# A change to a kernel

A Trainium2 kernel in raw Bass. Each change is traced through the code before it is run; then its result is given, and at the end why.

## The inputs

From the reference program:

~~~python
kernel_name = 'mk_perceiver_d4_seqx_r8_1b890d'
~~~

The reference program's inputs, by name, type and shape:

~~~text
x: float32 [1, 64, 128]
ctx_768: float32 [1, 6272, 96]
mask_BxS_bf1: bool [1, 64]
mask_BxS2_bf1: bool [1, 6272]
L0_xattn_Wq: float32 [128, 128]
L0_xattn_bq: float32 [128]
L0_xattn_Wk: float32 [96, 128]
L0_xattn_bk: float32 [128]
L0_xattn_Wv: float32 [96, 128]
L0_xattn_bv: float32 [128]
L0_xattn_Wo: float32 [128, 128]
L0_xattn_bo: float32 [128]
L0_xattn_ln_gamma: float32 [128]
L0_xattn_ln_beta: float32 [128]
L0_attn_ln0_g: float32 [128]
L0_attn_ln0_b: float32 [128]
L0_attn_ln1_g: float32 [128]
L0_attn_ln1_b: float32 [128]
L0_attn_time_decay: float32 [128]
L0_attn_time_first: float32 [128]
L0_attn_tm_k: float32 [128]
L0_attn_tm_v: float32 [128]
L0_attn_tm_r: float32 [128]
L0_attn_Wk: float32 [128, 128]
L0_attn_Wv: float32 [128, 128]
L0_attn_Wr: float32 [128, 128]
L0_attn_Wo: float32 [128, 128]
L0_attn_cm_k: float32 [128]
L0_attn_cm_r: float32 [128]
L0_attn_Wck: float32 [128, 512]
L0_attn_Wcv: float32 [512, 128]
L0_attn_Wcr: float32 [128, 128]
L0_ffn_w_router: float32 [128, 8]
L0_ffn_w1: float32 [8, 128, 512]
L0_ffn_b1: float32 [8, 512]
L0_ffn_w2: float32 [8, 512, 128]
L0_ffn_b2: float32 [8, 128]
L1_xattn_Wq: float32 [128, 128]
L1_xattn_bq: float32 [128]
L1_xattn_Wk: float32 [128, 96]
L1_xattn_bk: float32 [128]
L1_xattn_Wv: float32 [128, 96]
L1_xattn_bv: float32 [128]
L1_xattn_Wo: float32 [128, 128]
L1_xattn_bo: float32 [128]
L1_attn_w_qkv: float32 [128, 192]
L1_attn_w_o: float32 [128, 128]
L1_ffn_clip_x: float32 [1]
L1_ffn_clip_down: float32 [1]
L1_ffn_w_gate: float32 [352, 128]
L1_ffn_w_up: float32 [352, 128]
L1_ffn_w_down: float32 [128, 352]
L2_xattn_Wq: float32 [128, 128]
L2_xattn_Wk: float32 [96, 128]
L2_xattn_Wv: float32 [96, 128]
L2_xattn_W_film_in: float32 [128, 256]
L2_xattn_b_film_in: float32 [256]
L2_xattn_W_film_out: float32 [128, 256]
L2_xattn_b_film_out: float32 [256]
L2_xattn_g_norm_in: float32 [128]
L2_xattn_b_norm_in: float32 [128]
L2_xattn_g_norm_out: float32 [128]
L2_xattn_b_norm_out: float32 [128]
L2_xattn_g_ffn: float32 [128]
L2_xattn_b_ffn: float32 [128]
L2_xattn_W1: float32 [128, 512]
L2_xattn_b1: float32 [512]
L2_xattn_W2: float32 [512, 128]
L2_xattn_b2: float32 [128]
L2_xattn_log_dt: float32 [128]
L2_xattn_A_re: float32 [128, 64]
L2_xattn_A_im: float32 [128, 64]
L2_xattn_C_re: float32 [128, 64]
L2_xattn_C_im: float32 [128, 64]
L2_xattn_D_skip: float32 [128]
L2_xattn_mod_gate: float32 []
L2_attn_w_q: float32 [128, 128]
L2_attn_b_q: float32 [128]
L2_attn_w_k: float32 [128, 128]
L2_attn_b_k: float32 [128]
L2_attn_w_v: float32 [128, 128]
L2_attn_b_v: float32 [128]
L2_attn_w_o: float32 [128, 128]
L2_attn_b_o: float32 [128]
L2_ffn_in_proj_w: float32 [384, 128]
L2_ffn_in_proj_b: float32 [384]
L2_ffn_out_proj_w: float32 [128, 128]
L2_ffn_out_proj_b: float32 [128]
L2_ffn_ln1_g: float32 [128]
L2_ffn_ln1_b: float32 [128]
L2_ffn_ln2_g: float32 [128]
L2_ffn_ln2_b: float32 [128]
L2_ffn_w_group: float32 [128, 4]
L2_ffn_b_group: float32 [4]
L2_ffn_w_expert: float32 [4, 128, 2]
L2_ffn_b_expert: float32 [4, 2]
L2_ffn_w1: float32 [8, 128, 256]
L2_ffn_b1: float32 [8, 256]
L2_ffn_w2: float32 [8, 256, 128]
L2_ffn_b2: float32 [8, 128]
L3_xattn_Wq: float32 [128, 128]
L3_xattn_bq: float32 [128]
L3_xattn_Wkv: float32 [256, 96]
L3_xattn_bkv: float32 [256]
L3_xattn_Wo: float32 [128, 128]
L3_xattn_bo: float32 [128]
L3_attn_w_dec_attn: float32 [128, 128]
L3_attn_w_out: float32 [128, 256]
L3_attn_b_out: float32 [128]
L3_ffn_Wfc_s: float32 [128, 512]
L3_ffn_bfc_s: float32 [512]
L3_ffn_Wproj_s: float32 [512, 128]
L3_ffn_bproj_s: float32 [128]
L3_ffn_Wr: float32 [128, 8]
L3_ffn_Wfc: float32 [8, 128, 512]
L3_ffn_bfc: float32 [8, 512]
L3_ffn_Wproj: float32 [8, 512, 128]
L3_ffn_bproj: float32 [8, 128]
~~~

## The kernel

This version passes the check below. Parts that the changes do not touch are left out, as marked.

~~~python
from contextlib import ExitStack
from itertools import count, islice
import concourse.bass as bass
from concourse import mybir
import numpy as np
F32 = mybir.dt.float32
BF16 = mybir.dt.bfloat16
F16 = mybir.dt.float16
I32 = mybir.dt.int32
U8 = mybir.dt.uint8
ACT = mybir.ActivationFunctionType
ALU = mybir.AluOpType
# ... lines 13 to 19 left out
KEYS = 6272
# ... lines 21 to 24 left out
SUPER = 896
SUPERS = KEYS // SUPER
# ... lines 27 to 93 left out
    return sum(cols for _, _, cols in PACKS[pack])
# ... lines 95 to 123 left out
class Memory:
    def __init__(self, nc, ctx, dram):
# ... lines 126 to 138 left out
        self.ctx_top = sb("ctx_top", [CTX + 1, SUPERS + 1])
# ... lines 140 to 174 left out
        at, _, cols = column("rows", name)
# ... lines 176 to 200 left out
    for _ in range(count):
        mem.nc.tensor.matmul(mem.psum[:, 2, 0:512], mem.ones[:, :], spread(mem.ones[:, :], 1, [128, 4, 128]),
                             start=True, stop=True)
def pool_value_ones(mem, event):
    pool = mem.nc.gpsimd
    mem.pool_step(pool.memset(mem.values[:, KT_TILES * TILE_VALUES:], 0.0))
    pool.memset(mem.value_pairs[:, :, 2 * DH:PAIR], 1.0).then_inc(event, 1)
class EarlyValues:
    def __init__(self, mem, pack):
        self.mem, self.pack = mem, pack
        self.projected, self.copied = mem.sem(f"{pack}_early_projected"), mem.sem(f"{pack}_early_copied")
        self.units_projected = self.units_copied = 0
    def tiles(self, unit):
        first = unit // 2 * TPS + unit % 2 * 4
        tiles = range(first, first + (3 if unit % 2 else 4))
        return tiles, self.mem.psum[:, 5 + unit % 2, 0:len(tiles) * C]
    def pe(self, pe, count):
        for unit in range(self.units_projected, self.units_projected + count):
            tiles, bank = self.tiles(unit)
            if unit == 0:
                pe.wait_ge(self.mem.loaded[self.pack], 16)
                pe.wait_ge(self.mem.ones_row, 2)
            if unit >= 2:
                pe.wait_ge(self.copied, unit - 1)
            for i, t in enumerate(tiles):
                last = self.mem.nc.tensor.matmul(
                    bank[:, i * C:(i + 1) * C], self.mem.ctx_t[0:CTX + 1, t * 128:(t + 1) * 128],
                    self.mem.w(self.pack, "Wv"), start=True, stop=True)
            last.then_inc(self.projected, 1)
        self.units_projected += count
    def act(self, act, count):
        for unit in range(self.units_copied, self.units_copied + count):
            tiles, bank = self.tiles(unit)
            act.wait_ge(self.projected, unit + 1)
            self.mem.nc.scalar.activation(
                self.mem.value_pairs[:, tiles[0] * PAIRS:(tiles[-1] + 1) * PAIRS, 0:2 * DH],
                bank.rearrange("p (n r) -> p n r", r=2 * DH), ACT.Identity).then_inc(self.copied, 1)
        self.units_copied += count
def load_pack(mem, sp, pack):
    sp.dma_start(mem.packs[pack][:, :], mem.dram[pack]).then_inc(mem.loaded[pack], 16)
def load_later(mem, sp):
    for pack in ["l0a", "l0f"]:
        load_pack(mem, sp, pack)
    sp.dma_start(mem.experts[:, 0:width("experts0")], mem.dram["experts0"]).then_inc(mem.loaded["experts0"], 16)
    for pack in ["l1x", "l1a", "l1f", "l3f"]:
        load_pack(mem, sp, pack)
def stage_load(mem):
    nc, dram = mem.nc, mem.dram
    constants_set = mem.sem("constants_set")
    with nc.Block(no_gpsimd_drain=True) as block:
        @block.sync
        def _(sp):
            sp.dma_start(mem.x[:, :], dram["x"]).then_inc(mem.loaded["x"], 16)
            sp.dma_start(mem.packs["l0x"][:, 0:3 * C], dram["l0x"][:, 0:3 * C]).then_inc(mem.loaded["l0x"], 16)
            sp.dma_start(mem.packs["consts"][:, 0:CONSTS_FIRST], dram["consts"][:, 0:CONSTS_FIRST])\
                .then_inc(mem.loaded["consts_first"], 16)
            sp.dma_start(mem.rows[:, 0:C], dram["rows"][:, 0:C].to_broadcast([T, C]))\
                .then_inc(mem.loaded["rows_first"], 16)
            load_context(mem, sp)
        @block.vector
        def _(dve):
            nc.vector.memset(mem.ones[:, :], 1.0).then_inc(constants_set, 1)
            nc.vector.memset(mem.minus_half[:, :], -0.5).then_inc(constants_set, 1)
            ones_row(mem, nc.vector, 0)
            dve.wait_ge(constants_set, 2)
        @block.gpsimd
        def _(pool):
            ones_row(mem, nc.gpsimd, 1)
        @block.tensor
        def _(pe):
            pe.wait_ge(constants_set, 1)
            warm(mem, pe, WARMING)
def stage_first_attention(mem):
    nc = mem.nc
    pe_done, act_done, dve_done, pool_done = mem.pe_done, mem.act_done, mem.dve_done, mem.pool_done
    step = mem.dve_step
    pack = "l0x"
    ps = mem.psum
    ident = mem.w("consts", "ident")
    four_heads = mem.w("consts", "four_heads")
    NUMERATOR_BANK, DEN_BANK, Y_BANK, O_BANK = 1, 2, 0, 3
    RING, PROBS = 2, 4
# ... lines 283 to 289 stand in the diff
    act_done.stage("Q_stack")
    pe_done.stage("xnT", "Qp", "QT", "key_bound", "own", "projected")
    dve_done.stage("var", "xn", "xnT", "q_sum", "Qn", "QT", "Q_parts", "bounds", "key_gain", "weighed",
                   "OT", "out_var", "x")
    pool_done.stage("rstd", "q_rsqrt", "out_rstd")
    def sem(name):
        return mem.sem(f"{pack}_{name}")
    keys_projected, high_ready, low_ready = sem("keys_projected"), sem("high_ready"), sem("low_ready")
    stacked = [sem(f"stacked{b}") for b in range(len(BATCHES))]
    rows_ready, turned, queries_stacked, first_stacked = (
        sem("rows_ready"), sem("turned"), sem("queries_stacked"), sem("first_stacked"))
    def stacked_with(u):
        return stacked[next(b for b, (lo, hi) in enumerate(BATCHES) if lo <= u < hi)], 16 * len(OF_SYNC[0] if u == 0 else blocks)
    values_projected, values_copied = sem("values_projected"), sem("values_copied")
    scores_ready, probs_ready = sem("scores_ready"), sem("probs_ready")
    pv_done = sem("pv_done")
    squares_ready, norms_ready = sem("squares_ready"), sem("norms_ready")
    key_rsqrt_ready, scales_ready = sem("key_rsqrt_ready"), sem("scales_ready")
    def tiles_of(u):
        return slice(u * TPS, (u + 1) * TPS)
    stack = mem.wide[:, :].bitcast(F16).rearrange("p (u g k) -> p u g k", u=SUPERS, g=G)
    parts_of_keys = mem.experts[:, 0:KEYS].bitcast(F16).rearrange("p (u n k) -> p u n k", u=SUPERS, n=2)
    probs = mem.ring[:, 0:PROBS * H * T].rearrange("p (b n) -> p b n", b=PROBS)
    wo_halves = mem.w(pack, "Wo").rearrange("p (b n) -> p b n", b=2)
    own_head = mem.w("consts", "own_head").rearrange("p (a n) -> p a n", a=2)
    own_sum = mem.w("consts", "own_sum").rearrange("p (a n) -> p a n", a=2)
    with ExitStack() as local:
        def sb(name, shape, dt=F32):
            return local.enter_context(nc.sbuf_tensor(f"{pack}_{name}", shape, dt))
        keys_abs = sb("keys_abs", [CTX + 1, C])
        key_gain, exp_gain = sb("key_gain", [C, 1]), sb("exp_gain", [C, 1])
        bound, power, inverse = sb("bound", [C, 1]), sb("power", [C, 1]), sb("inverse", [C, 1])
        zeros16 = sb("zeros16", [1, 4 * T], BF16)
        xnT = sb("xnT", [C, T])
        QT = sb("QT", [C, T])
        Qbd = sb("Qbd", [C, HG, T])
        Q_high, Q_low = sb("Q_high", [C, HG * T], F16), sb("Q_low", [C, HG * T], F16)
        Q_stack = sb("Q_stack", [C, G, HG * T], F16)
        OT = sb("OT", [C, 2, T])
        weighed, rden = sb("weighed", [C, 2, 2, T]), sb("rden", [C, 2, T])
        residual = sb("residual", [T, C])
        Qp, Qn, sq = sb("Qp", [T, C]), sb("Qn", [T, C]), sb("sq", [T, C])
        q_sum, q_rsqrt = sb("q_sum", [T, 1]), sb("q_rsqrt", [T, 1])
        squares = mem.experts[:, KEYS:KEYS + 2 * SUPER].rearrange("p (n k) -> p n k", n=2)
        norm_rows = mem.experts[0:64, KEYS + 2 * SUPER:KEYS + 2 * SUPER + 512]            .rearrange("q (p t) -> q p t", t=4)
        key_sums, key_scale = sb("key_sums", [128, KT_TILES]), sb("key_scale", [128, KT_TILES])
        z, zn = sb("z", [T, C]), sb("zn", [T, C])
        with nc.Block(no_gpsimd_drain=True) as block:
            @block.sync
            def _(sp):
                sp.dma_start(mem.packs["consts"][:, CONSTS_FIRST:], mem.dram["consts"][:, CONSTS_FIRST:])\
                    .then_inc(mem.loaded["consts"], 16)
                sp.dma_start(mem.rows[:, C:], mem.dram["rows"][:, C:].to_broadcast([T, width("rows") - C]))\
                    .then_inc(mem.loaded["rows"], 16)
                sp.dma_start(mem.mask8[:, :], mem.dram["context_mask"]).then_inc(mem.loaded["mask"], 16)
                sp.dma_start(mem.packs["l0x"][:, 3 * C:], mem.dram["l0x"][:, 3 * C:])\
                    .then_inc(mem.loaded["l0x_rest"], 16)
                def turn_norms(u):
                    sp.wait_ge(rows_ready, u + 1)
                    for quarter, first, tiles in [(0, 0, 4), (1, 4, 3)]:
                        sp.dma_start(key_sums[:, u * TPS + first:u * TPS + first + tiles],
                                     norm_rows[32 * quarter:32 * quarter + 1, :, 0:tiles]).then_inc(turned, 16)
                def stack_keys(b):
                    lo, hi = BATCHES[b]
                    sp.wait_ge(high_ready, 2 * hi)
                    sp.wait_ge(low_ready, 2 * hi)
                    for g, block_row in OF_SYNC[b]:
                        sp.dma_start(stack[32 * block_row:32 * block_row + 32, lo:hi, g, :],
                                     parts_of_keys[32 * g:32 * g + 32, lo:hi, block_row % 2, :]).then_inc(stacked[b], 16)
                sp.wait_ge(*dve_done.at("Q_parts"))
                for g in range(G):
                    for block_row in range(2):
                        sp.dma_start(Q_stack[32 * block_row:32 * block_row + 32, g, :], Q_high[32 * g:32 * g + 32, :])\
                            .then_inc(queries_stacked, 16)
                turn_norms(0)
                stack_keys(0)
                turn_norms(1)
                stack_keys(1)
                turn_norms(2)
                stack_keys(2)
                turn_norms(3)
                stack_keys(3)
                turn_norms(4)
                turn_norms(5)
                stack_keys(4)
                turn_norms(6)
                for lo, _ in BATCHES:
                    sp.wait_ge(*stacked_with(lo))
                sp.wait_ge(first_stacked, 16 * len(OF_POOL))
                sp.wait_ge(turned, 32 * SUPERS)
                sp.wait_ge(norms_ready, SUPERS)
                load_later(mem, sp)
            @block.tensor
            def _(pe):
                def keys(n):
                    if n >= 2:
                        pe.wait_ge(low_ready, n - 1)
                        pe.wait_ge(squares_ready, n - 1)
                    nc.tensor.matmul(ps[:, 1 + n % 2, 0:HALF], mem.w(pack, "Wk"),
                                     mem.ctx_t[0:CTX + 1, n * HALF:(n + 1) * HALF], start=True, stop=True)\
                        .then_inc(keys_projected, 1)
                def values(u):
                    if u >= 2:
                        pe.wait_ge(values_copied, u - 1)
                    for j in range(TPS):
                        key = u * SUPER + j * 128
                        last = nc.tensor.matmul(ps[:, 4 + 2 * (u % 2) + j // 4, (j % 4) * C:(j % 4 + 1) * C],
                                                mem.ctx_t[0:CTX + 1, key:key + 128], mem.w(pack, "Wv"),
                                                start=True, stop=True)
                    last.then_inc(values_projected, 1)
                def norms(u):
                    pe.wait_ge(squares_ready, 2 * u + 2)
                    if u:
                        pe.wait_ge(rows_ready, u)
                    for quarter, first, tiles in [(0, 0, 4), (1, 4, 3)]:
                        last = nc.tensor.matmul(ps[32 * quarter:32 * quarter + 32, 0, 0:128 * tiles], mem.ones[:, 0:32],
                                                squares[:, u % 2, 128 * first:128 * (first + tiles)],
                                                start=True, stop=True)
                    last.then_inc(norms_ready, 1)
                warm(mem, pe, 2)
                pe.wait_ge(mem.loaded["consts_first"], 16)
                pe.wait_ge(*dve_done.at("xn"))
                nc.tensor.transpose(ps[0:C, 3, 0:T], mem.xn[:, :], ident[0:T, 0:T]).then_inc(*pe_done.mark("xnT"))
                pe.wait_ge(mem.loaded[pack], 16)
                pe.wait_ge(mem.ones_row, 2)
                pe.wait_ge(mem.loaded["ctx0"], 16)
                values(0)
                pe.wait_ge(*dve_done.at("xnT"))
                nc.tensor.matmul(ps[0:T, 3, 192:320], xnT[:, :], mem.w(pack, "Wq"), start=True, stop=True)\
                    .then_inc(*pe_done.mark("Qp"))
                values(1)
                pe.wait_ge(mem.loaded["ctx1"], 16)
                values(2)
                pe.wait_ge(*dve_done.at("Qn"))
                nc.tensor.transpose(ps[0:C, 3, 320:384], Qn[:, :], ident[0:T, 0:T]).then_inc(*pe_done.mark("QT"))
                keys(0)
                keys(1)
                values(3)
                norms(0)
                pe.wait_ge(mem.loaded["ctx2"], 16)
                values(4)
                pe.wait_ge(*dve_done.at("bounds"))
                nc.tensor.matmul(ps[:, 3, 64:192], mem.ones[0:CTX + 1, :], keys_abs[:, :], start=True, stop=True)\
                    .then_inc(*pe_done.mark("key_bound"))
                values(5)
                pe.wait_ge(mem.loaded["ctx3"], 16)
                values(6)
                keys(2)
                keys(3)
                norms(1)
                keys(4)
                pe.wait_ge(*act_done.at("Q_stack"))
                pe.wait_ge(queries_stacked, 16 * 2 * G)
                pe.wait_ge(values_copied, SUPERS)
                pe.wait_ge(mem.value_ones, 1)
                def scores(t):
                    u, j, pair = t // TPS, t % TPS, 2 * (t % RING)
                    pe.wait_ge(*stacked_with(u))
                    if t >= RING:
                        pe.wait_ge(probs_ready, t - RING + 1)
                    for g in range(G):
                        last = nc.tensor.matmul(ps[:, 4 + pair + g // 2, (g % 2) * 256:(g % 2 + 1) * 256],
                                                stack[0:STACK, u, g, j * 128:(j + 1) * 128],
                                                Q_stack[0:STACK, g, :], start=True, stop=True)
                    last.then_inc(scores_ready, 1)
                def weigh(t):
                    pe.wait_ge(probs_ready, t + 1)
                    for pair in range(PAIRS):
                        quarter, half, at = pair % 4, pair // 4, t * TILE_VALUES + pair * PAIR
# ... lines 459 to 463 left out
                def prepare(t):
                    for tile in (t, t + 1):
                        u, j = tile // TPS, tile % TPS
                        if j == 0 and u + 2 < SUPERS:
                            norms(u + 2)
                        if j in (2, 4) and u + AHEAD < SUPERS:
# ... lines 470 to 501 left out
            def _(act):
# ... lines 503 to 538 left out
                for t in range(KT_TILES):
# ... lines 540 to 550 left out
                    if j in (3, 5) and u + AHEAD < SUPERS:
                        square(2 * (u + AHEAD) + j // 4)
            @block.gpsimd
            def _(pool):
# ... lines 555 to 565 left out
                for u in range(SUPERS):
# ... lines 567 to 571 left out
            def _(dve):
# ... lines 573 to 636 left out
                step(v.tensor_reduce(mem.ctx_top[:, SUPERS:SUPERS + 1], mem.ctx_top[:, 0:SUPERS], AX_X, ALU.max))
                v.tensor_scalar(keys_abs[:, :], keys_abs[:, :], mem.ctx_top[:, SUPERS:SUPERS + 1], None, ALU.mult)\
# ... lines 639 to 661 left out
                for u in range(2, SUPERS):
# ... lines 663 to 732 left out
def stage_long_attention(mem, level):
# ... lines 734 to 743 left out
    HALVES = 2 * SUPERS
    STACK = 98
    BATCHES = [(0, 2), (2, 4), (4, 6), (6, 7)]
# ... lines 747 to 761 left out
    order += [p for u in range(2, SUPERS) for p in [("V", u), ("K", 2 * u), ("K", 2 * u + 1)]]
# ... lines 763 to 773 left out
    stacked = [sem(f"stacked{b}") for b in range(len(BATCHES))]
# ... lines 775 to 783 left out
    def stacked_with(u):
        return stacked[next(b for b, (lo, hi) in enumerate(BATCHES) if lo <= u < hi)], 16 * PER_BATCH
# ... lines 786 to 789 left out
    stack = mem.wide[:, :].bitcast(F16).rearrange("p (u g k) -> p u g k", u=SUPERS, g=G)
    parts_of_keys = mem.experts[:, 0:KEYS].bitcast(F16).rearrange("p (u n k) -> p u n k", u=SUPERS, n=2)
# ... lines 792 to 798 left out
    with ExitStack() as local:
# ... lines 800 to 826 left out
        with nc.Block(no_gpsimd_drain=True) as block:
            @block.sync
            def _(sp):
                for b, (lo, hi) in enumerate(BATCHES):
# ... lines 831 to 847 left out
            def _(pe):
# ... lines 849 to 880 left out
                nc.tensor.matmul(ps[:, 0, 320:321], keys_abs[:, :], mem.ctx_top[:, SUPERS:SUPERS + 1],
# ... lines 882 to 900 left out
                if ready < SUPERS:
                    pe.wait_ge(values_copied, SUPERS - ready)
# ... lines 903 to 2237 left out
def stage_topk_attention(mem):
# ... lines 2239 to 2265 left out
    with ExitStack() as local:
        def sb(name, shape, dt=F32):
            return local.enter_context(nc.sbuf_tensor("l2x_" + name, shape, dt))
        S = mem.wide[:, :].rearrange("p (r k) -> p r k", r=R)
        left = mem.values[:, 0:KEYS]
        ctx_tiles = mem.ring[:, :]
        zeros16 = sb("zeros16", [1, CHUNK], BF16)
        refuse = sb("refuse", [128, 128], BF16)
        not_chosen = mem.ring[:, 0:KEYS // 2].bitcast(BF16)
        token8 = sb("token8", [C, T], U8)
        token_mask = sb("token_mask", [C, T])
        zT, QT, Qbd = sb("zT", [C, T]), sb("QT", [C, T]), sb("Qbd", [C, H2, T])
        Q_ctx = sb("Q_ctx", [CTX + 2, H2 * T])
        state_kernel = StateKernel(mem, sb)
        candidates = sb("candidates", [128, CHUNKS, 8])
        best, best_exp = sb("best", [128, TOPK // 8, 8]), sb("best_exp", [128, TOPK // 8, 8])
        minus_max = sb("minus_max", [128, R])
        total, inverse = sb("total", [128, R]), sb("inverse", [128, R])
        pick = sb("pick", [128, R, 2 * T])
        turnedT = mem.values[:, 0:KT_TILES * T].rearrange("p (n t) -> p n t", t=T)
        pooled, pooledT, contextT = sb("pooled", [2 * T, CTX]), sb("pooledT", [CTX, T]), sb("contextT", [C, T])
        a, aT = sb("a", [T, C]), sb("aT", [C, T])
        spare = mem.experts[:, StateKernel.COLUMNS:]
        film, pre, hidden = (spare[:, n * 4 * T:(n + 1) * 4 * T].rearrange("p (n t) -> p n t", t=T) for n in range(3))
        padded = spare[:, 12 * T:14 * T - 1]
        products = mem.values[:, 0:T * T].rearrange("p (t l) -> p t l", l=T)
        mixed = sb("mixed", [C, T])
        x_mid, h, hT = sb("x_mid", [T, C]), sb("h", [T, C]), spare[:, 14 * T:15 * T]
        out = a
        with nc.Block(no_gpsimd_drain=True) as block:
            @block.sync
            def _(sp):
                for name in ["l2a", "l2f", "l3a"]:
                    load_pack(mem, sp, name)
                sp.dma_start(token8[:, :], mem.dram["token_mask"].to_broadcast([C, T])).then_inc(masks_loaded, 16)
                sp.wait_ge(remade, CHUNKS)
                sp.dma_start(ctx_tiles, mem.dram["ctx_tiles"]).then_inc(tiles_loaded, 16)
                sp.wait_ge(tiles_loaded, 16)
            @block.tensor
            def _(pe):
                def keep_on(count):
                    for _ in range(count):
                        nc.tensor.matmul(ps[:, 3, :], mem.ones[0:CTX + 1, :], mem.ctx_t[0:CTX + 1, 0:CHUNK],
                                         start=True, stop=True)
                keep_on(3)
                pe.wait_ge(*dve_done.at("z"))
                pe.wait_ge(mem.loaded["l2x"], 16)
                nc.tensor.transpose(ps[0:C, 0, 0:T], mem.xn[:, :], ident[0:T, 0:T]).then_inc(*pe_done.mark("zT"))
                pe.wait_ge(*dve_done.at("zT"))
                nc.tensor.matmul(ps[0:C, 0, 128:192], w("Wq"), zT[:, :], start=True, stop=True)\
                    .then_inc(*pe_done.mark("QT"))
                keep_on(1)
                pe.wait_ge(*dve_done.at("Qbd"))
                nc.tensor.matmul(ps[0:CTX, 0, 256:512], w("WkT"), Qbd[:, :, :], start=True, stop=True)\
                    .then_inc(*pe_done.mark("Q_ctx"))
                keep_on(1)
                pe.wait_ge(*dve_done.at("Q_ctx"))
                pe.wait_ge(mem.loaded["mask"], 32)
                for r in range(R):
                    for c in range(CHUNKS):
                        lo, hi = chunk_keys(c)
                        n = r * CHUNKS + c
                        if n >= 4:
                            pe.wait_ge(scores_copied, n - 3)
                        bank = ps[:, 4 + n % 4, 0:hi - lo]
                        nc.tensor.matmul(bank, Q_ctx[:, 128 * r:128 * r + 128], mem.ctx_t[:, lo:hi],
                                         start=True, stop=True).then_inc(scores_ready, 1)
                pe.wait_ge(*dve_done.at("a"))
                nc.tensor.transpose(ps[0:C, 0, 64:128], a[:, :], ident[0:T, 0:T]).then_inc(*pe_done.mark("aT"))
                pe.wait_ge(scores_copied, R * CHUNKS)
                for c in range(CHUNKS):
                    lo, hi = chunk_keys(c)
                    if c >= 4:
                        pe.wait_ge(weighed, c - 3)
                    pe.wait_ge(masked, next(n for n, (_, end) in enumerate(MASK_PIECES, 1) if c < end))
                    bank = ps[:, 4 + c % 4, 0:hi - lo]
                    nc.tensor.matmul(bank, refuse[:, :], not_chosen[:, lo:hi], start=True, stop=False)
                    nc.tensor.matmul(bank, Q_ctx[:, 0:128], mem.ctx_t[:, lo:hi], start=False, stop=True)\
                        .then_inc(remade, 1)
                pe.wait_ge(weighed, CHUNKS)
                for b in range(BLOCKS):
                    nc.tensor.matmul(ps[:, 1 + b, :], zeros16[:, 0:128], zeros16[:, :], start=True, stop=False)
# ... lines 2348 to 2354 stand in the diff
                    for t in range(KT_TILES):
                        at = t % TPB
                        if at == 0 and r == R - 1:
                            pe.wait_ge(kept, t // TPB + 1)
                        last = nc.tensor.matmul(ps[:, 1 + t // TPB, at * T:(at + 2) * T],
                                                S[:, r, t * 128:(t + 1) * 128], pick[:, r, :],
                                                start=False,
                                                stop=r == R - 1 and at == TPB - 1)
                        if r == R - 1 and at == TPB - 1:
                            last.then_inc(turned, 1)
                pe.wait_ge(tiles_loaded, 16)
                for t in range(KT_TILES):
                    if t % TPB == 0:
                        pe.wait_ge(turned_copied, t // TPB + 1)
                    side = slice((t % 2) * T, (t % 2 + 1) * T)
                    last = nc.tensor.matmul(ps[side, 0, 0:CTX], turnedT[:, t, :],
                                            ctx_tiles[:, t * CTX:(t + 1) * CTX],
                                            start=t < 2, stop=t >= KT_TILES - 2)
                last.then_inc(*pe_done.mark("pooled"))
                pe.wait_ge(*dve_done.at("pooled"))
                nc.tensor.matmul(ps[0:CTX, 1, 0:T], pooled[:, :], mem.w("consts", "both_halves"), start=True,
                                 stop=True)\
                    .then_inc(*pe_done.mark("pooledT"))
                pe.wait_ge(*dve_done.at("pooledT"))
                nc.tensor.matmul(ps[0:C, 0, 0:T], w("Wv"), pooledT[:, :], start=True, stop=True)\
                    .then_inc(*pe_done.mark("contextT"))
                pe.wait_ge(*dve_done.at("contextT"))
                for n in range(4):
                    half = slice((n % 2) * C, (n % 2 + 1) * C)
                    last = nc.tensor.matmul(ps[0:C, 4, n * T:(n + 1) * T],
                                            w(["W_film_in", "W_film_out"][n // 2])[:, half], contextT[:, :],
                                            start=True, stop=True)
                last.then_inc(*pe_done.mark("film"))
                pe.wait_ge(*dve_done.at("film_out"))
                nc.tensor.transpose(ps[0:T, 6, 0:C], mixed[:, :], ident).then_inc(*pe_done.mark("mixed"))
                pe.wait_ge(*dve_done.at("h"))
                nc.tensor.transpose(ps[0:C, 0, 0:T], h[:, :], ident[0:T, 0:T]).then_inc(*pe_done.mark("hT"))
                pe.wait_ge(*dve_done.at("hT"))
                for n in range(HID // C):
                    last = nc.tensor.matmul(ps[0:C, 1, n * T:(n + 1) * T], w("W1")[:, n * C:(n + 1) * C],
                                            hT[:, :], start=True, stop=True)
                last.then_inc(*pe_done.mark("hidden"))
                pe.wait_ge(*act_done.at("hidden"))
                for n in range(HID // C):
                    last = nc.tensor.matmul(ps[0:T, 2, 0:C], hidden[:, n, :], w("W2")[:, n * C:(n + 1) * C],
                                            start=n == 0, stop=n == HID // C - 1)
                last.then_inc(*pe_done.mark("out"))
            @block.scalar
            def _(act):
                for n in range(R * CHUNKS):
                    lo, hi = chunk_keys(n % CHUNKS)
                    act.wait_ge(scores_ready, n + 1)
                    nc.scalar.activation(S[:, n // CHUNKS, lo:hi], ps[:, 4 + n % 4, 0:hi - lo], ACT.Identity)\
                        .then_inc(scores_copied, 1)
                state_kernel.act(act)
                for r in range(R):
                    if r == R - 1:
                        act.wait_ge(*dve_done.at(f"max{r}"))
                        nc.scalar.activation(S[:, r, :], S[:, r, :], ACT.Exp, bias=minus_max[:, r:r + 1])\
                            .then_inc(*act_done.mark(f"exp{r}"))
                    act.wait_ge(*dve_done.at(f"best{r}"))
                    nc.scalar.activation(best_exp[:, :, :], best[:, :, :], ACT.Exp, bias=minus_max[:, r:r + 1],
                                         accum_out=total[:, r:r + 1]).then_inc(*act_done.mark(f"total{r}"))
                    if r == 0:
                        act.wait_ge(*dve_done.at("left0"))
                        act.wait_ge(*dve_done.at("refuse"))
                        for first, end in MASK_PIECES:
                            keys = slice(chunk_keys(first)[0], chunk_keys(end - 1)[1])
                            ins = nc.scalar.activation(not_chosen[:, keys], left[:, keys], ACT.Relu,
                                                       bias=mem.ones[:, 0:1], scale=2.0 ** -126)
                            ins.then_inc(masked, 1)
                        for c in range(CHUNKS):
                            lo, hi = chunk_keys(c)
                            act.wait_ge(remade, c + 1)
                            nc.scalar.activation(S[:, 0, lo:hi], ps[:, 4 + c % 4, 0:hi - lo], ACT.Exp,
                                                 bias=minus_max[:, 0:1]).then_inc(weighed, 1)
                for b in range(BLOCKS):
                    lo, hi = b * TPB, min(KT_TILES, (b + 1) * TPB)
                    act.wait_ge(turned, b + 1)
                    nc.scalar.activation(turnedT[:, lo:hi, :],
# ... lines 2435 to 2622 left out
def layouts(a):
# ... lines 2624 to 2709 left out
    out["bias_rows"] = np.full((2, SUPERS, G, SUPER), BIAS_ROW, np.float16)
# ... lines 2711 to 2725 left out
~~~

## The check

Each version is built for the chip and then run in the instruction-level simulator with its race detector on. The run must end, and the outputs must be finite and agree with the reference within bounds. A version can fail by a data race, a semaphore race, a deadlock, NaN or inf, wrong values, a read of memory that it has not written, or a refusal by the build. The simulator fills memory that was never written with NaN and refuses most reads of bytes that still belong to an earlier tile.

## Change 1, to the kernel above

~~~diff
--- before.py
+++ after.py
@@ -283,7 +283,7 @@
     HALVES = 2 * SUPERS
     STACK = 96
     AHEAD = 3
-    BATCHES = [(0, 1), (1, 3), (3, 4), (4, 5), (5, 7)]
+    BATCHES = [(u, u + 1) for u in range(SUPERS)]
     blocks = [(g, block_row) for g in range(G) for block_row in range(3)]
     OF_POOL = [(g, 2) for g in range(2)]
     OF_SYNC = [[block for block in blocks if b or block not in OF_POOL] for b in range(len(BATCHES))]
@@ -2348,7 +2348,7 @@
                 for r in range(R):
                     if r == R - 1:
                         pe.wait_ge(*dve_done.at(f"best{r}"))
-                        for _ in range(10):
+                        for _ in range(6):
                             nc.tensor.matmul(ps[:, 0, :], mem.ones[0:CTX + 1, :], mem.ctx_t[0:CTX + 1, 0:CHUNK],
                                              start=True, stop=True)
                     pe.wait_ge(*dve_done.at(f"picks{r}"))
~~~

### Trace

1. Hunk 1, in `stage_first_attention`: `BATCHES` goes from five ranges, (0,1), (1,3), (3,4), (4,5), (5,7), to seven ranges of one unit, (0,1) to (6,7). It feeds `OF_SYNC`, the `stacked` semaphores, `stacked_with`, `stack_keys` and the sync queue's closing loop. Hunk 2, in `stage_topk_attention`: the filler matmuls into `ps[:, 0, :]` for the last `r` go from 10 to 6.

2. What is derived from the list. `SUPERS` is 6272 / 896 = 7, so `[(u, u + 1) for u in range(SUPERS)]` has indices 0 to 6. `stacked = [sem(f"stacked{b}") for b in range(len(BATCHES))]` now makes seven semaphores, stacked0 to stacked6. `OF_SYNC` also gets seven entries: entry 0 lacks the two blocks of `OF_POOL`, entries 1 to 6 hold all of `blocks`. Two more semaphores are allocated. The Trainium skill gives 256 per core; the total in use cannot be formed from the printed lines, so that is left there.

3. Wait counts. `stacked_with(u)` picks the one batch with `lo <= u < hi`, now batch u, with threshold `16 * len(OF_SYNC[0] if u == 0 else blocks)`. `stack_keys(b)` issues one DMA per entry of `OF_SYNC[b]`, each with `.then_inc(stacked[b], 16)`. For each batch that is issued, increments and threshold therefore agree. The DMA shapes shrink to `lo:hi` of one unit, and both sides use the same slice, so shapes match.

4. Does the earlier issue of batch 1 read keys that are not there yet? `stack_keys(1)` now waits `high_ready` and `low_ready` at `2 * hi` = 4 and copies unit 1 only, whose halves are n = 2 and 3. Batch 2 waits for 6 and copies unit 2, batch 3 for 8, batch 4 for 10. Each wait names the last half of the unit copied, provided the left-out producers increment once per half, as `pe.wait_ge(low_ready, n - 1)` in `keys` implies. The copies stay covered.

5. Which batches does the sync queue issue? The calls are written out by hand: `stack_keys(0)`, then 1, 2, 3 and 4, with `turn_norms` 0 to 6 between them. The hunk does not touch these calls. Under the old list index 4 was (5, 7), so five calls covered units 0 to 6. Under the new list index 4 is (4, 5), and the calls cover units 0 to 4 only. Units 5 and 6 get no `stack_keys`.

6. Could something else raise stacked5 and stacked6? The pool's two blocks belong to the first batch: `OF_POOL` is removed only where `b` is 0, and it is counted on `first_stacked`. Later thresholds equal all of `blocks`, which `OF_SYNC[b]` assigns to the sync queue. The pool and scalar bodies are partly left out, but no printed line increments `stacked[b]` other than `stack_keys`.

7. Follow the waits. After `turn_norms(6)` the sync queue runs `for lo, _ in BATCHES: sp.wait_ge(*stacked_with(lo))`. For lo = 0 to 4 the counts arrive. For lo = 5 it waits on stacked5, still 0. Nothing later on this queue could raise it, since only `load_later` follows.

8. On the tensor queue, `scores(t)` does `pe.wait_ge(*stacked_with(u))` with u = `t // TPS`. `TPS` is 896 / 128 = 7, so t = 0 to 34 use units 0 to 4. The call for t = 35 has u = 5 and waits on stacked5 as well. Scores from there on never come, and the scalar loop over `KT_TILES` starves. Even if the sync queue stalled earlier, say in `turn_norms(6)`, the run would still not end.

9. Does anything unordered come first? Every score matmul on units 0 to 4 waits for that unit's full DMA count. That agrees with the Trainium skill's DMA page, where only the full 16 per DMA says the data has landed. Unit 5 is waited for rather than read early, so no unwritten `stack` bytes are touched.

10. Hunk 2. The fillers use `start=True, stop=True` on bank 0 with no increment, and no wait counts them. The later `pooled` matmuls into `ps[side, 0, 0:CTX]` use `start=t < 2`, once for each of the two partition halves, so they overwrite without relying on the fillers. Removing four alters only timing.

11. Forecast: the wait on stacked5, by the sync queue's closing loop and by `scores(35)`, has no increment to meet it on any schedule. It is certain and comes in the first attention stage, well before hunk 2. The kernel hangs there.

Verdict before the run: it deadlocks (chance of passing: 2 in 100).

### Result

The version deadlocked.

~~~text
DeadlockException: Deadlock detected!
simulate(): machine quiescent with 17 timeline(s) still parked — deadlock:
  core 0 I-1273: parked on SemWait { wait: SyncWait { sync_type: semaphore, id: 153, ant_name: Some("l0x_scores_ready"), wait_mode: sem_ge_imm, wait_value: Some(36), wait_reg: None }, receive_overhead_ns: 4 }
  core 0 I-1345: parked on SemWait { wait: SyncWait { sync_type: semaphore, id: 128, ant_name: Some("dve_done"), wait_mode: sem_ge_imm, wait_value: Some(12), wait_reg: None }, receive_overhead_ns: 35 }
  core 0 I-1508: parked on SemWait { wait: SyncWait { sync_type: semaphore, id: 155, ant_name: Some("l0x_pv_done"), wait_mode: sem_ge_imm, wait_value: Some(49), wait_reg: None }, receive_overhead_ns: 7 }
[cut]
~~~

## Trying a fix

Steps 5 to 8 already found it: `stack_keys` stops at 4. The printed wait for `l0x_scores_ready` at 36 needs the increment of `scores(35)`, held at stacked5. The other printed waits, `dve_done` at 12 and `l0x_pv_done` at 49, are likely downstream; the message is cut.

~~~diff
--- before.py
+++ after.py
@@ -366,11 +366,13 @@
                 turn_norms(1)
                 stack_keys(1)
+                stack_keys(2)
                 turn_norms(2)
-                stack_keys(2)
+                stack_keys(3)
                 turn_norms(3)
-                stack_keys(3)
+                stack_keys(4)
                 turn_norms(4)
                 turn_norms(5)
-                stack_keys(4)
+                stack_keys(5)
+                stack_keys(6)
                 turn_norms(6)
                 for lo, _ in BATCHES:
~~~

All seven semaphores now receive their DMAs. Each unit is stacked between the same `turn_norms` calls as in the passing kernel: 1 and 2 before `turn_norms(2)`, 5 and 6 before `turn_norms(6)`. The key waits still reach 6, 8, 10 and 14 there, so no new circular wait should arise, and the closing loop still guards `load_later`. Two more batches of DMAs and a left-out reader of `BATCHES` are the remaining risks, both small. Chance of passing: 92 in 100.

The patched version passed the check.

The pass confirms that units 5 and 6 lacked their copies; the patched version was not run on a chip. The patch cures the fault and keeps both hunks, though neither was run alone. It gives up little: unit 5 is still copied only after `turn_norms(5)`, as in the passing kernel, although `stack_keys(5)` needs no count from that call and might stand earlier.

## Why change 1 failed

The rule comes from the code: a `wait_ge` whose count no increment can reach cannot end. Before the change, five ranges matched five calls, and the last call covered units 5 and 6 together, so every semaphore that was waited on was also raised. A chip would hang too; the Trainium skill's page Debugging Trainium Hangs lists unsatisfiable semaphore waits as a cause.

The trace in hindsight. Steps 5, 7 and 8 decided it, and they hold: the hand-written calls were counted against the list, and the missing batch was followed to both queues that wait on it. Step 9 is loose for unit 0: `stacked[0]` leaves out the two blocks of `OF_POOL`, which `first_stacked` counts, and no wait of the tensor queue on `first_stacked` is among the printed lines.

Step 6 rested partly on left-out pool and scalar bodies; the patched version, which changes only the sync queue's calls and passes, supports its reading. Step 4 rested on left-out producers of `high_ready` and `low_ready`; the patched version keeps those waits, and the simulator raised no objection. The six fillers of hunk 2 also stand in the patched version, as step 10 expected. The semaphore total left open in step 2 was no obstacle, since the build went through.

To carry over. When a list that sizes semaphores and wait loops is lengthened, count the hand-written calls that index it: each entry that is waited on needs its increments issued, by such a call or by another instruction.
